# A change to a kernel

A Trainium2 kernel in Tile for eight cores. Each change is traced through the code before it is run; then its result is given, and at the end why.

## The inputs

From the reference program:

~~~python
kernel_name = 'mk_seq_postln_d2_jaxref_r8_26dfa7'
~~~

The reference program's inputs, by name, type and shape, before any split over the cores:

~~~text
L0_attn_x: bfloat16 [16, 256, 128]
L0_attn_gamma: bfloat16 [128]
L0_attn_w_qkv: bfloat16 [128, 3072]
L0_attn_w_out: bfloat16 [1024, 128]
L0_attn_pm_k: bfloat16 [16, 16, 64]
L0_attn_pm_v: bfloat16 [16, 16, 64]
L0_ffn_w_gate: bfloat16 [352, 128]
L0_ffn_w_up: bfloat16 [352, 128]
L0_ffn_w_down: bfloat16 [128, 352]
L1_attn_emb_weight: bfloat16 [32, 16]
L1_attn_qkv_w: bfloat16 [3072, 128]
L1_attn_o_w: bfloat16 [128, 1024]
L1_ffn_gate_w: bfloat16 [16, 128]
L1_ffn_expert_bias: bfloat16 [16]
L1_ffn_w_gate: bfloat16 [16, 128, 128]
L1_ffn_w_up: bfloat16 [16, 128, 128]
L1_ffn_w_down: bfloat16 [16, 128, 128]
L1_ffn_shared_gate_w: bfloat16 [128, 128]
L1_ffn_shared_up_w: bfloat16 [128, 128]
L1_ffn_shared_down_w: bfloat16 [128, 128]
~~~

## The kernel

This version passes the check below.

~~~python
import numpy as np
import ml_dtypes
import concourse.bass as bass
import concourse.tile as tile
from concourse import mybir
F32 = mybir.dt.float32
BF16 = mybir.dt.bfloat16
F16 = mybir.dt.float16
I32 = mybir.dt.int32
ACT = mybir.ActivationFunctionType
ALU = mybir.AluOpType
AX = mybir.AxisListType
_EDGES = [0, 1, 2, 3, 4, 5, 6, 7, 8, 12, 16, 23, 32, 46, 64, 91]
MAGIC = float(1.5 * 2.0 ** 22)
def input_shard_spec():
    return {"L0_attn_x": (("core_a", "core_b", "hbm"), None, None)}
def _bucket_onehot():
    oh = np.zeros((32, 512), np.float32)
    for m in range(511):
        rel = 255 - m
        b = int(np.searchsorted(_EDGES, abs(rel), side="right")) - 1
        oh[b + (16 if rel > 0 else 0), m] = 1.0
    return oh
def kernel(tc, ins, outs):
    nc = tc.nc
    out = outs[0]
    bf = lambda a: a.astype(ml_dtypes.bfloat16)
    with (
        tc.sbuf_pool(name="const", bufs=1) as cp,
        tc.sbuf_pool(name="work", bufs=2) as wp,
        tc.psum_pool(name="ps_a", bufs=3) as ps_a,
        tc.psum_pool(name="ps_m", bufs=1) as ps_m,
        tc.psum_pool(name="ps_y", bufs=1) as ps_y,
    ):
        def load(eng, shape, src, name, dt=BF16):
            t = cp.tile(shape, dt, name=name)
            eng.dma_start(out=t[:], in_=src)
            return t
        def inline(arr, name):
            return nc.inline_tensor(bf(np.ascontiguousarray(arr, dtype=np.float32)), name="c_" + name)
        with tc.block(schedule_with_timeline_sim=True):
            x0 = load(nc.sync, [128, 4, 128], ins["L0_attn_x"].rearrange("b (u p) d -> p (b u) d", p=128), "x0")
            ident = load(nc.sync, [128, 128], inline(np.eye(128), "ident")[:, :], "ident")
            gamma = load(nc.sync, [128, 1], ins["L0_attn_gamma"].rearrange("(p o) -> p o", o=1), "gamma")
            wqkv0 = cp.tile([128, 3072], BF16, name="wqkv0")
            for c in range(3):
                nc.scalar.dma_start(out=wqkv0[:, c * 1024:(c + 1) * 1024],
                                    in_=ins["L0_attn_w_qkv"][:, c * 1024:(c + 1) * 1024])
            kk, qq = np.meshgrid(np.arange(128) % 64, np.arange(64), indexing="ij")
            cmask = load(nc.sync, [128, 64], inline(np.where(kk <= qq, 0.0, -240000.0), "mask")[:, :], "cmask")
            hm = (np.arange(128)[:, None] // 16 == np.arange(8)[None, :]).astype(np.float32)
            par = ((np.arange(128)[:, None] // 16) % 2 == np.arange(2)[None, :]).astype(np.float32)
            hmt = load(nc.sync, [128, 10], inline(np.concatenate([hm, par], 1), "hm")[:, :], "hmt")
            pmk = load(nc.sync, [128, 2, 64], ins["L0_attn_pm_k"].rearrange("(g h) p d -> (h p) g d", g=2), "pmk")
            pmv = cp.tile([128, 2, 65], BF16, name="pmv")
            nc.vector.memset(pmv[:], 1.0)
            nc.sync.dma_start(out=pmv[:, :, 0:64], in_=ins["L0_attn_pm_v"].rearrange("(g h) p d -> (h p) g d", g=2))
            wout0 = load(nc.sync, [128, 8, 128], ins["L0_attn_w_out"].rearrange("(i p) d -> p i d", p=128), "wout0")
            NW = 6 * 128 + 352
            wq_nat = cp.tile([128, NW], BF16, name="wq_nat")
            nc.vector.memset(wq_nat[:, 256:384], 0.0)
            nc.vector.memset(wq_nat[:, 640:768], 0.0)
            for j, k in enumerate(("L0_ffn_w_gate", "L0_ffn_w_up")):
                v = wq_nat[:, j * 384:(j + 1) * 384].rearrange("p (c d) -> p c d", c=3)
                nc.sync.dma_start(out=v[:, 0:2, :], in_=ins[k][0:256, :].rearrange("(c p) d -> p c d", p=128))
                nc.sync.dma_start(out=v[0:96, 2, :], in_=ins[k][256:352, :])
            nc.sync.dma_start(out=wq_nat[:, 768:], in_=ins["L0_ffn_w_down"][:, :])
            emb = load(nc.sync, [32, 16], ins["L1_attn_emb_weight"][:, :], "emb")
            oh = load(nc.sync, [32, 512], inline(_bucket_onehot(), "oh")[:, :], "oh")
            flip = load(nc.sync, [128, 128], inline(np.eye(128)[::-1], "flip")[:, :], "flip")
            ebias = load(nc.sync, [128, 16], ins["L1_ffn_expert_bias"][:].partition_broadcast(128), "ebias")
            wqkv1 = cp.tile([128, 1, 3072], BF16, name="wqkv1")
            nc.sync.dma_start_transpose(out=wqkv1[:], in_=ins["L1_attn_qkv_w"][:, :])
            ow1 = cp.tile([128, 8, 128], BF16, name="ow1")
            nc.sync.dma_start_transpose(out=ow1[:], in_=ins["L1_attn_o_w"][:, :])
            gwT = cp.tile([128, 1, 16], BF16, name="gwT")
            nc.sync.dma_start_transpose(out=gwT[:], in_=ins["L1_ffn_gate_w"][:, :])
            w1 = {}
            for k in ("gate", "up", "down"):
                t = cp.tile([128, 1, 2176], BF16, name="w1" + k)
                nc.sync.dma_start_transpose(out=t[:, :, 0:2048],
                                            in_=ins["L1_ffn_w_" + k].rearrange("e i d -> (e i) d"))
                nc.sync.dma_start_transpose(out=t[:, :, 2048:2176], in_=ins["L1_ffn_shared_%s_w" % k][:, :])
                w1[k] = t
            mhalf = cp.tile([128, 4], F32, name="mhalf")
            nc.gpsimd.memset(mhalf[:], -0.5)
            shift = cp.tile([128, 1], F32, name="shift")
            nc.gpsimd.memset(shift[:], -5.0)
            ident32 = cp.tile([128, 128], F32, name="ident32")
            nc.vector.tensor_copy(out=ident32[:], in_=ident[:])
            ident16 = cp.tile([128, 128], F16, name="ident16")
            nc.vector.tensor_copy(out=ident16[:], in_=ident[:])
            gam32 = cp.tile([128, 1], F32, name="gam32")
            nc.vector.tensor_copy(out=gam32[:], in_=gamma[:])
            recs = cp.tile([128, 2, 64], F32, name="recs")
            Vh, Vl, VA1, cpad, QKh, QKl, QK1 = [], [], [], [], [], [], []
            for b in range(2):
                t = cp.tile([128, 2, 16, 65], F16, name="Vh%d" % b)
                nc.gpsimd.memset(t[:, :, :, 64:65], 1.0)
                Vh.append(t)
                t = cp.tile([128, 2, 16, 65], F16, name="Vl%d" % b)
                nc.gpsimd.memset(t[:, :, :, 64:65], 0.0)
                Vl.append(t)
                VA1.append(Vh[b])
                QKh.append(cp.tile([128, 8, 2, 256], F16, name="qkh%d" % b))
                t = cp.tile([128, 2, 128], BF16, name="cpad%d" % b)
                nc.gpsimd.memset(t[:], 0.0)
                cpad.append(t)
            IDS = {F32: ident32, F16: ident16, BF16: ident}
            cnt = [0]
            def evac(o, a):
                cnt[0] += 1
                if cnt[0] % 2 == 0:
                    nc.vector.tensor_copy(out=o, in_=a)
                else:
                    nc.scalar.copy(out=o, in_=a)
            def quant(src, dst, nb, tag, pool_eng=None, y=None, m=None):
                e2 = pool_eng or nc.vector
                n = nb * 16
                am = wp.tile([128, nb], F32, name="q_am" + tag)
                sc = wp.tile([128, nb], F32, name="q_sc" + tag)
                ri = wp.tile([128, nb], F32, name="q_ri" + tag)
                y = wp.tile([128, n], F32, name="q_y" + tag, bufs=1)[:] if y is None else y
                m = wp.tile([128, n], F32, name="q_m" + tag, bufs=1)[:] if m is None else m
                blk = lambda a: a.rearrange("p (b k) -> p b k", k=16)
                bc = lambda a: a.unsqueeze(2).to_broadcast([128, nb, 16])
                nc.vector.tensor_reduce(out=am[:], in_=blk(src), axis=AX.X, op=ALU.max, apply_absolute_value=True)
                nc.vector.tensor_scalar(out=sc[:], in0=am[:], scalar1=1.0 / 6.0, scalar2=1e-12, op0=ALU.mult, op1=ALU.max)
                nc.vector.tensor_scalar(out=ri[:], in0=sc[:], scalar1=float(1 + 2.0 ** -22), scalar2=None, op0=ALU.mult)
                nc.vector.reciprocal(out=ri[:], in_=ri[:])
                e2.tensor_tensor(out=blk(y), in0=blk(src), in1=bc(ri[:]), op=ALU.mult)
                nc.vector.tensor_scalar(out=m.bitcast(I32), in0=y.bitcast(I32), scalar1=0x7F800000, scalar2=None,
                                        op0=ALU.bitwise_and)
                nc.vector.tensor_scalar(out=m, in0=m, scalar1=1.0, scalar2=MAGIC, op0=ALU.max, op1=ALU.mult)
                e2.tensor_tensor(out=y, in0=y, in1=m, op=ALU.add)
                e2.tensor_tensor(out=y, in0=y, in1=m, op=ALU.subtract)
                e2.tensor_tensor(out=blk(dst), in0=blk(y), in1=bc(sc[:]), op=ALU.mult)
            def ln_tile(b):
                return wp.tile([128, 2, 128], F32, name="ln_r%d" % b, bufs=1)
            def ln_finish(b, r, dst):
                st = wp.tile([128, 2, 6], F32, name="ln_st%d" % b, bufs=1)
                mv = wp.tile([128, 2, 2], F32, name="ln_mv%d" % b, bufs=1)
                for t in range(2):
                    nc.vector.bn_stats(out=st[:, t, :], in_=r[:, t, :])
                    nc.vector.bn_aggr(out=mv[:, t, :], in_=st[:, t, :])
                nc.vector.tensor_scalar(out=mv[:, :, 1:2], in0=mv[:, :, 1:2], scalar1=1e-5, scalar2=None, op0=ALU.add)
                nc.gpsimd.tensor_tensor(out=mv[:, :, 1:2], in0=mv[:, :, 1:2], in1=mhalf[:, 0:2].unsqueeze(2), op=ALU.pow)
                for t in range(2):
                    nc.vector.tensor_scalar(out=dst[:, t, :], in0=r[:, t, :], scalar1=mv[:, t, 0:1],
                                            scalar2=mv[:, t, 1:2], op0=ALU.subtract, op1=ALU.mult)
            def transpose2(src, dt):
                ps = ps_m.tile([128, 256], dt, name="mm")
                for t in range(2):
                    nc.tensor.transpose(ps[:, t * 128:(t + 1) * 128], src[:, t, :], IDS[dt][:])
                return ps
            ss = cp.tile([128, 4], F32, name="ss")
            def rms():
                sq = wp.tile([128, 4, 128], F32, name="Ppm", bufs=1)
                nc.vector.tensor_tensor(out=sq[:], in0=x0[:], in1=x0[:], op=ALU.mult)
                nc.vector.tensor_reduce(out=ss[:], in_=sq[:], axis=AX.X, op=ALU.add)
                nc.vector.tensor_scalar(out=ss[:], in0=ss[:], scalar1=1.0 / 128, scalar2=1e-6, op0=ALU.mult, op1=ALU.add)
                nc.gpsimd.tensor_tensor(out=ss[:], in0=ss[:], in1=mhalf[:], op=ALU.pow)
            pmkT = cp.tile([128, 2, 128], F16, name="pmkT")
            pmvb = cp.tile([128, 2, 8, 65], BF16, name="pmvb")
            def setup_pm():
                pmz = wp.tile([128, 2, 2, 64], BF16, name="pmz", bufs=1)
                nc.gpsimd.tensor_tensor(out=pmz[:], in0=pmk[:].unsqueeze(2).to_broadcast([128, 2, 2, 64]),
                                        in1=hmt[:, 8:10].unsqueeze(1).unsqueeze(3).to_broadcast([128, 2, 2, 64]), op=ALU.mult)
                ps = ps_m.tile([128, 256], BF16, name="mm")
                for g in range(2):
                    nc.tensor.transpose(ps[:, g * 128:(g + 1) * 128], pmz[:, g].rearrange("p a d -> p (a d)"), ident[:])
                nc.scalar.copy(out=pmkT[:].rearrange("p g m -> p (g m)"), in_=ps[:])
                for g in range(2):
                    nc.gpsimd.tensor_tensor(out=pmvb[:, g], in0=pmv[:, g].unsqueeze(1).to_broadcast([128, 8, 65]),
                                            in1=hmt[:, 0:8].unsqueeze(2).to_broadcast([128, 8, 65]), op=ALU.mult)
            def proj(w, parts, put_qk, put_v):
                last = len(parts) - 1
                for i in range(4):
                    ps = ps_a.tile([128, 2, 2, 256], F32, name="a")
                    for k in range(2):
                        for j in range(2):
                            for u, xT in enumerate(parts):
                                c = j * 1024 + (2 * i + k) * 128
                                nc.tensor.matmul(ps[:, k, j, :], w[:, c:c + 128], xT[:],
                                                 start=(u == 0 and j == 0), stop=(u == last), skip_group_check=True)
                    put_qk(i, ps[:])
                    yield 0.6 * len(parts)
                for t in range(2):
                    ps = ps_a.tile([128, 2, 512], F32, name="a")
                    for c in range(2):
                        for u, xT in enumerate(parts):
                            nc.tensor.matmul(ps[:, c, :], xT[:, t * 128:(t + 1) * 128], w[:, 2048 + c * 512:2048 + (c + 1) * 512],
                                             start=(u == 0), stop=(u == last))
                    put_v(t, ps[:].rearrange("p c (h d) -> p (c h) d", h=8))
                    yield 0.6 * len(parts)
            def l0_attn(b):
                ts = slice(2 * b, 2 * b + 2)
                hb = wp.tile([128, 2, 128], F32, name="hb32%d" % b, bufs=1)
                for t in range(2):
                    nc.vector.tensor_scalar(out=hb[:, t, :], in0=x0[:, 2 * b + t, :], scalar1=ss[:, 2 * b + t:2 * b + t + 1],
                                            scalar2=None, op0=ALU.mult)
                ps = transpose2(hb, F32)
                hhi = wp.tile([128, 256], F16, name="hhi%d" % b, bufs=1)
                hlo = wp.tile([128, 256], F16, name="hlo%d" % b, bufs=1)
                nc.scalar.mul(out=hhi[:], in_=ps[:], mul=gam32[:])
                nc.vector.scalar_tensor_tensor(out=hlo[:], in0=ps[:], scalar=gam32[:], in1=hhi[:], op0=ALU.mult, op1=ALU.subtract)
                yield 1.0
                if b == 0:
                    setup_pm()
                qkh = QKh[b]
                qkl = wp.tile([128, 8, 2, 256], F16, name="qkl%d" % b, bufs=1)
                def put_qk(i, ps):
                    nc.scalar.copy(out=qkh[:, 2 * i:2 * i + 2], in_=ps)
                    nc.vector.tensor_tensor(out=qkl[:, 2 * i:2 * i + 2], in0=ps, in1=qkh[:, 2 * i:2 * i + 2], op=ALU.subtract)
                def put_v(t, ps):
                    nc.scalar.copy(out=Vh[b][:, t, :, 0:64], in_=ps)
                    nc.vector.tensor_tensor(out=Vl[b][:, t, :, 0:64], in0=ps, in1=Vh[b][:, t, :, 0:64], op=ALU.subtract)
                yield from proj(wqkv0[:], (hhi, hlo), put_qk, put_v)
                Ppm = wp.tile([128, 2, 256], F32, name="Ppm", bufs=1)
                Pph = wp.tile([128, 2, 256], BF16, name="Pph%d" % b, bufs=1)
                Ppl = wp.tile([128, 2, 256], BF16, name="Ppl%d" % b, bufs=1)
                sp = ps_m.tile([128, 2, 256], F32, name="mm")
                for u, q in enumerate((qkh, qkl)):
                    for g in range(2):
                        for i in range(4):
                            nc.tensor.matmul(sp[32 * i:32 * i + 32, g, :], pmkT[:, g, 32 * i:32 * i + 32], q[:, 4 * g + i, 0, :],
                                             start=(u == 0 and g == 0), stop=(u == 1), tile_position=(0, 32 * i), skip_group_check=True)
                nc.scalar.activation(out=Ppm[:], in_=sp[:], func=ACT.Exp, scale=0.125)
                nc.vector.tensor_copy(out=Pph[:], in_=Ppm[:])
                nc.gpsimd.tensor_tensor(out=Ppl[:], in0=Ppm[:], in1=Pph[:], op=ALU.subtract)
                yield 0.6
                res = ln_tile(b)
                for t in range(2):
                    an = wp.tile([128, 2, 512], F32, name="an%d" % b, bufs=1)
                    sp = ps_a.tile([128, 2, 8, 64], F32, name="a")
                    for a in range(2):
                        nc.tensor.matmul(sp[:, a], ident[:], cmask[:].unsqueeze(1).to_broadcast([128, 8, 64]),
                                         start=True, stop=True, skip_group_check=True)
                    for kq, (kk_, qq_) in enumerate(((qkh, qkh), (qkl, qkh), (qkh, qkl))):
                        for i in range(8):
                            for w in range(2):
                                for a in range(2):
                                    pr = slice(64 * a, 64 * a + 64)
                                    tw = slice(t * 128 + w * 64, t * 128 + w * 64 + 64)
                                    nc.tensor.matmul(sp[64 * w:64 * w + 64, a, i, :], kk_[pr, i, 1, tw], qq_[pr, i, 0, tw],
                                                     start=False, stop=True, skip_group_check=True)
                    P = wp.tile([128, 2, 8, 64], F32, name="P%d" % b, bufs=1)
                    Ph = wp.tile([128, 2, 8, 64], BF16, name="Ph%d" % b, bufs=1)
                    Pl = wp.tile([128, 2, 8, 64], BF16, name="Pl%d" % b, bufs=1)
                    nc.scalar.activation(out=P[:], in_=sp[:], func=ACT.Exp, scale=0.125)
                    nc.vector.tensor_copy(out=Ph[:], in_=P[:])
                    nc.gpsimd.tensor_tensor(out=Pl[:], in0=P[:], in1=Ph[:], op=ALU.subtract)
                    yield 2.0
                    for r in range(2):
                        op = ps_a.tile([128, 2, 512], F32, name="a")
                        for u, pm in enumerate((Pph, Ppl)):
                            for w in range(2):
                                for hg in range(2):
                                    tw = slice(t * 128 + w * 64, t * 128 + w * 64 + 64)
                                    nc.tensor.matmul(op[64 * hg:64 * hg + 64, w, 0:260], pm[:, hg, tw],
                                                     pmvb[:, hg, 4 * r:4 * r + 4, :].rearrange("p h d -> p (h d)"),
                                                     start=(u == 0), stop=True, skip_group_check=True)
                        for pu, vu in ((Ph, Vh[b]), (Ph, Vl[b]), (Pl, Vh[b])):
                            for j in range(4):
                                for w in range(2):
                                    for hg in range(2):
                                        h = 8 * hg + 4 * r + j
                                        kr = slice(64 * w, 64 * w + 64)
                                        nc.tensor.matmul(op[64 * hg:64 * hg + 64, w, 65 * j:65 * j + 65],
                                                         pu[kr, h % 2, h // 2, :], vu[kr, t, h, :],
                                                         start=False, stop=True, skip_group_check=True)
                        ov = op[:, :, 0:260].rearrange("p w (h d) -> p w h d", h=4)
                        o0 = b * 32 + t * 16 + r * 8
                        rv = recs[:, 0, o0:o0 + 8].rearrange("p (w h) -> p w h", w=2)
                        nc.vector.reciprocal(out=rv.unsqueeze(3), in_=ov[:, :, :, 64:65])
                        nc.vector.tensor_tensor(out=an[:, :, r * 256:(r + 1) * 256].rearrange("p w (h d) -> p w h d", h=4),
                                                in0=ov[:, :, :, 0:64], in1=rv.unsqueeze(3).to_broadcast([128, 2, 4, 64]),
                                                op=ALU.mult)
                        yield 1.5
                    ps = ps_a.tile([128, 4, 2, 2, 64], F32, name="a")
                    for j in range(4):
                        for w in range(2):
                            nc.tensor.transpose(ps[:, j, :, w, :], an[:, w, j * 128:(j + 1) * 128], ident32[:])
                    hi = wp.tile([128, 4, 2, 2, 64], F16, name="aThi%d" % b, bufs=1)
                    lo = wp.tile([128, 4, 2, 2, 64], F16, name="aTlo%d" % b, bufs=1)
                    nc.scalar.copy(out=hi[:], in_=ps[:])
                    nc.vector.tensor_tensor(out=lo[:], in0=ps[:], in1=hi[:], op=ALU.subtract)
                    yield 1.5
                    yps = ps_y.tile([128, 128], F32, name="y")
                    for j in range(4):
                        for hg in range(2):
                            for u, aT in enumerate((hi, lo)):
                                nc.tensor.matmul(yps[:], aT[:, j, hg].rearrange("p w q -> p (w q)"), wout0[:, 4 * hg + j, :],
                                                 start=(j == 0 and hg == 0 and u == 0), stop=(j == 3 and hg == 1 and u == 1))
                    nc.vector.tensor_tensor(out=res[:, t, :], in0=yps[:], in1=x0[:, 2 * b + t], op=ALU.add)
                    yield 1.0
                x1 = cp.tile([128, 2, 128], F32, name="x1_%d" % b)
                ln_finish(b, res, x1)
                X[b] = x1
                yield 1.5
            WS, XS = 64.0, 16.0
            wguh = cp.tile([128, 2, 352], F16, name="wguh")
            wgul = cp.tile([128, 2, 352], F16, name="wgul")
            wdT = cp.tile([128, 3, 128], F16, name="wdT")
            G_bias = cp.tile([128, 16, 384], BF16, name="G_bias")
            def setup_ffn0():
                for j in range(3):
                    c0, n = (j * 384, 384) if j < 2 else (768, 352)
                    wq_q = wp.tile([128, 384], F32, name="wq_q", bufs=1)
                    quant(wq_nat[:, c0:c0 + n], wq_q[:, 0:n], n // 16, "w%d" % (j // 2), pool_eng=nc.gpsimd)
                    yield 3.0
                    ps = ps_m.tile([128, 512], F32, name="mm")
                    for c in range(3):
                        k = 128 if (c < 2 or j < 2) else 96
                        nc.tensor.transpose(ps[0:k, c * 128:(c + 1) * 128], wq_q[:, c * 128:c * 128 + k], ident32[:])
                    if j < 2:
                        nc.scalar.mul(out=wguh[:, j, :], in_=ps[:, 0:352], mul=WS)
                        nc.vector.scalar_tensor_tensor(out=wgul[:, j, :], in0=ps[:, 0:352], scalar=WS, in1=wguh[:, j, :],
                                                       op0=ALU.mult, op1=ALU.subtract)
                    else:
                        nc.scalar.copy(out=wdT[:, 0:2, :], in_=ps[:, 0:256].rearrange("p (c d) -> p c d", c=2))
                        nc.scalar.copy(out=wdT[0:96, 2, :], in_=ps[0:96, 256:384])
                    yield 3.0
            def setup_bias():
                tps = ps_m.tile([128, 512], F32, name="mm")
                nc.tensor.matmul(tps[0:16, :], emb[:], oh[:], start=True, stop=True)
                tsb = wp.tile([16, 512], BF16, name="tsb", bufs=1)
                nc.scalar.mul(out=tsb[:], in_=tps[0:16, :], mul=8.0)
                tdram = nc.dram_tensor("bias_tab", [16, 512], BF16)
                nc.sync.dma_start(out=tdram[:, :], in_=tsb[:])
                base = tdram[:, :]
                yield 1.0
                skew = bass.AP(base.tensor, base.offset, [[1, 128], [512, 16], [1, 384]])
                nc.sync.dma_start(out=G_bias[:], in_=skew)
            def l0_ffn(b):
                x1 = X[b]
                xq = wp.tile([128, 2, 128], F32, name="hb32%d" % b, bufs=1)
                quant(x1[:].rearrange("p t d -> p (t d)"), xq[:].rearrange("p t d -> p (t d)"), 16, "x")
                yield 3.0
                ps = transpose2(xq, F32)
                xqh = wp.tile([128, 256], F16, name="xqh%d" % b, bufs=1)
                xql = wp.tile([128, 256], F16, name="xql%d" % b, bufs=1)
                nc.scalar.mul(out=xqh[:], in_=ps[:], mul=XS)
                nc.vector.scalar_tensor_tensor(out=xql[:], in0=ps[:], scalar=XS, in1=xqh[:], op0=ALU.mult, op1=ALU.subtract)
                yield 1.0
                hf = wp.tile([128, 2, 352], F32, name="hf%d" % b, bufs=1)
                hq = wp.tile([128, 2, 352], F16, name="hq%d" % b, bufs=1)
                for t in range(2):
                    gp = ps_a.tile([128, 2, 512], F32, name="a")
                    for j in range(2):
                        for u, (xx, ww) in enumerate(((xqh, wguh), (xqh, wgul), (xql, wguh))):
                            nc.tensor.matmul(gp[:, j, 0:352], xx[:, t * 128:(t + 1) * 128], ww[:, j, :], start=(u == 0), stop=(u == 2))
                    sg = wp.tile([128, 352], F32, name="sg")
                    nc.scalar.activation(out=sg[:], in_=gp[:, 0, 0:352], func=ACT.Silu, scale=1.0 / (WS * XS))
                    nc.vector.scalar_tensor_tensor(out=hf[:, t, :], in0=gp[:, 1, 0:352], scalar=1.0 / (WS * XS), in1=sg[:],
                                                   op0=ALU.mult, op1=ALU.mult)
                    yield 1.5
                for t in range(2):
                    quant(hf[:, t, :], hq[:, t, :], 22, "h")
                    yield 3.0
                res = ln_tile(b)
                for t in range(2):
                    ps = ps_m.tile([128, 3, 128], F16, name="mm")
                    for c in range(3):
                        n = 128 if c < 2 else 96
                        nc.tensor.transpose(ps[0:n, c, :], hq[:, t, c * 128:c * 128 + n], ident16[:])
                    hqT = wp.tile([128, 3, 128], F16, name="hqT")
                    nc.scalar.copy(out=hqT[:, 0:2, :], in_=ps[:, 0:2, :])
                    nc.scalar.copy(out=hqT[0:96, 2, :], in_=ps[0:96, 2, :])
                    yps = ps_y.tile([128, 128], F32, name="y")
                    for c in range(3):
                        n = 128 if c < 2 else 96
                        nc.tensor.matmul(yps[:], hqT[0:n, c, :], wdT[0:n, c, :], start=(c == 0), stop=(c == 2))
                    nc.vector.tensor_tensor(out=res[:, t, :], in0=yps[:], in1=x1[:, t, :], op=ALU.add)
                    yield 1.0
                x2 = cp.tile([128, 2, 128], F32, name="x2_%d" % b)
                ln_finish(b, res, x2)
                X[b] = x2
                yield 1.5
            def l1_attn(b):
                x2 = X[b]
                x2b = wp.tile([128, 2, 128], F16, name="x2b%d" % b, bufs=1)
                nc.gpsimd.tensor_copy(out=x2b[:], in_=x2[:])
                ps = transpose2(x2b, F16)
                x2T = wp.tile([128, 256], F16, name="xT%d" % b, bufs=1)
                nc.vector.tensor_copy(out=x2T[:], in_=ps[:])
                qk = QKh[b]
                yield 1.0
                yield from proj(wqkv1[:, 0, :], (x2T,), lambda i, ps: evac(qk[:, 2 * i:2 * i + 2], ps),
                                lambda t, ps: evac(VA1[b][:, t, :, 0:64], ps))
                an = Vl[b][:].rearrange("p t h d -> p (t h d)")[:, 0:2048].rearrange("p (t n) -> p t n", t=2)
                for c in range(4):
                    Ps = []
                    for u in range(2):
                        i = 2 * c + u
                        sp = ps_a.tile([128, 2, 512], F32, name="a")
                        for a in range(2):
                            gb = G_bias[:, 2 * i + a, :]
                            rhs = bass.AP(gb.tensor, gb.offset, [list(gb.ap[0]), [128, 2], [1, 256]])
                            nc.tensor.matmul(sp[:, a, :], flip[:], rhs, start=True, stop=True, skip_group_check=True)
                        for k in range(2):
                            kt = 1 - k
                            for a in range(2):
                                pr = slice(64 * a, 64 * a + 64)
                                nc.tensor.matmul(sp[:, a, k * 256:(k + 1) * 256], qk[pr, i, 1, kt * 128:kt * 128 + 128],
                                                 qk[pr, i, 0, :], start=False, stop=True, skip_group_check=True)
                        P = wp.tile([128, 2, 2, 256], F16, name=("Ph%d", "Pl%d", "aTlo%d")[i % 3] % b, bufs=1)
                        nc.scalar.activation(out=P[:].rearrange("p a k q -> p a (k q)"), in_=sp[:], func=ACT.Exp,
                                             scale=0.125, bias=shift[:])
                        Ps.append(P)
                        yield 1.0
                    op = ps_a.tile([128, 2, 512], F32, name="a")
                    for q in range(2):
                        first = True
                        for j in range(4):
                            for k in range(2):
                                kt = 1 - k
                                nc.tensor.matmul(op[:, q, 65 * j:65 * j + 65], Ps[j // 2][:, j % 2, k, q * 128:(q + 1) * 128],
                                                 VA1[b][:, kt, 4 * c + j, :], start=first, stop=(k == 1),
                                                 skip_group_check=True)
                                first = False
                    ov = op[:, :, 0:260].rearrange("p b (h d) -> p b h d", h=4)
                    rv = recs[:, 1, b * 32 + c * 8:b * 32 + c * 8 + 8].rearrange("p (b h) -> p b h", b=2)
                    nc.vector.reciprocal(out=rv.unsqueeze(3), in_=ov[:, :, :, 64:65])
                    nc.vector.tensor_tensor(out=an[:, :, c * 256:(c + 1) * 256].rearrange("p b (h d) -> p b h d", h=4),
                                            in0=ov[:, :, :, 0:64], in1=rv.unsqueeze(3).to_broadcast([128, 2, 4, 64]),
                                            op=ALU.mult)
                    yield 1.0
                res = ln_tile(b)
                for t in range(2):
                    yield 0.5
                    ps = ps_m.tile([128, 1024], F16, name="mm")
                    for i in range(8):
                        nc.tensor.transpose(ps[:, i * 128:(i + 1) * 128], an[:, t, i * 128:(i + 1) * 128], ident16[:])
                    aT = wp.tile([128, 1024], F16, name="aThi%d" % b, bufs=1)
                    evac(aT[:], ps[:])
                    yps = ps_m.tile([128, 128], F32, name="mm")
                    for i in range(8):
                        nc.tensor.matmul(yps[:], aT[:, i * 128:(i + 1) * 128], ow1[:, i, :], start=(i == 0), stop=(i == 7))
                    nc.vector.tensor_tensor(out=res[:, t, :], in0=yps[:], in1=x2[:, t, :], op=ALU.add)
                x3 = cp.tile([128, 2, 128], F32, name="x3_%d" % b)
                ln_finish(b, res, x3)
                X[b] = x3
                yield 1.5
            gwT32 = cp.tile([128, 16], F32, name="gwT32")
            def l1_ffn(b):
                x3 = X[b]
                if b == 0:
                    nc.gpsimd.tensor_copy(out=gwT32[:], in_=gwT[:, 0, :])
                ps = transpose2(x3, F32)
                x3T = wp.tile([128, 256], F16, name="xT%d" % b, bufs=1)
                nc.vector.tensor_copy(out=x3T[:], in_=ps[:])
                x3T32 = wp.tile([128, 256], F32, name="xT32")
                nc.scalar.copy(out=x3T32[:], in_=ps[:])
                gps = ps_m.tile([128, 32], F32, name="mm")
                for t in range(2):
                    nc.tensor.matmul(gps[:, t * 16:(t + 1) * 16], x3T32[:, t * 128:(t + 1) * 128], gwT32[:], start=True, stop=True,
                                     skip_group_check=True)
                sc = wp.tile([128, 2, 16], F32, name="r_sc")
                nc.scalar.activation(out=sc[:].rearrange("p t e -> p (t e)"), in_=gps[:], func=ACT.Tanh, scale=0.5)
                nc.vector.tensor_scalar(out=sc[:], in0=sc[:], scalar1=0.5, scalar2=0.5, op0=ALU.mult, op1=ALU.add)
                se = wp.tile([128, 2, 16], F32, name="r_se")
                nc.vector.tensor_tensor(out=se[:], in0=sc[:], in1=ebias[:].unsqueeze(1).to_broadcast([128, 2, 16]), op=ALU.add)
                m8 = wp.tile([128, 2, 8], F32, name="r_m8")
                rp = wp.tile([128, 2, 16], F32, name="r_rp")
                for t in range(2):
                    nc.vector.max(out=m8[:, t, :], in_=se[:, t, :])
                    nc.vector.match_replace(out=rp[:, t, :], in_to_replace=m8[:, t, :], in_values=se[:, t, :], imm_value=-3.0e38)
                nc.vector.tensor_scalar(out=rp[:], in0=rp[:], scalar1=-1.0e38, scalar2=None, op0=ALU.is_lt)
                nc.vector.tensor_tensor(out=rp[:], in0=rp[:], in1=sc[:], op=ALU.mult)
                rs = wp.tile([128, 2], F32, name="r_rs")
                nc.vector.tensor_reduce(out=rs[:], in_=rp[:], axis=AX.X, op=ALU.add)
                nc.vector.reciprocal(out=rs[:], in_=rs[:])
                nc.vector.tensor_scalar(out=rs[:], in0=rs[:], scalar1=2.826, scalar2=None, op0=ALU.mult)
                nc.vector.tensor_tensor(out=cpad[b][:, :, 0:16], in0=rp[:], in1=rs[:].unsqueeze(2).to_broadcast([128, 2, 16]), op=ALU.mult)
                ps = transpose2(cpad[b], BF16)
                cT = wp.tile([128, 256], BF16, name="cT%d" % b, bufs=1)
                nc.vector.tensor_copy(out=cT[:], in_=ps[:])
                yield 3.0
                yps = (ps_y.tile([128, 2, 128], F32, name="y") if b == 0 else ps_m.tile([128, 2, 128], F32, name="mm"))
                groups = [[16]] + [[2 * g, 2 * g + 1] for g in range(8)]
                for n, es in enumerate(groups):
                    ne = len(es)
                    if n % 2 == 1:
                        cb = ps_a.tile([128, 4, 256], F32, name="a")
                        for k in range(4):
                            e = es[0] + k
                            nc.tensor.matmul(cb[:, k, :], ident[:, e:e + 1].to_broadcast([128, 128]), cT[:], start=(k % 2 == 0), stop=True,
                                             skip_group_check=True)
                        cbs = wp.tile([128, 4, 256], F16, name="cbs%d" % b, bufs=2)
                        nc.scalar.copy(out=cbs[:], in_=cb[:])
                    gu = ps_a.tile([128, 2, 2, 256], F32, name="a")
                    for k, e in enumerate(es):
                        ec = slice(e * 128, (e + 1) * 128)
                        nc.tensor.matmul(gu[:, 0, k, :], w1["gate"][:, 0, ec], x3T[:], start=(k == 0), stop=True, skip_group_check=True)
                        nc.tensor.matmul(gu[:, 1, k, :], w1["up"][:, 0, ec], x3T[:], start=(k == 0), stop=True, skip_group_check=True)
                    sg = wp.tile([128, 2, 256], F16, name="sg1")
                    nc.scalar.activation(out=sg[:, 0:ne], in_=gu[:, 0, 0:ne, :], func=ACT.Silu)
                    hT_ = wp.tile([128, 2, 256], F16, name="hT1")
                    nc.vector.tensor_tensor(out=hT_[:, 0:ne], in0=gu[:, 1, 0:ne, :], in1=sg[:, 0:ne], op=ALU.mult)
                    if es != [16]:
                        h2 = wp.tile([128, 2, 256], F16, name="hT2")
                        k = 2 * ((n - 1) % 2)
                        (nc.gpsimd if n % 3 == 1 else nc.vector).tensor_tensor(out=h2[:], in0=cbs[:, k:k + 2], in1=hT_[:], op=ALU.mult)
                        hT_ = h2
                    for k, e in enumerate(es):
                        for t in range(2):
                            nc.tensor.matmul(yps[:, t, :], hT_[:, k, t * 128:(t + 1) * 128], w1["down"][:, 0, e * 128:(e + 1) * 128],
                                             start=(n == 0 and t == 0), stop=(e == 15), skip_group_check=True)
                    yield 1.0
                res = ln_tile(b)
                nc.vector.tensor_tensor(out=res[:], in0=yps[:], in1=x3[:], op=ALU.add)
                x4 = cp.tile([128, 2, 128], BF16, name="x4_%d" % b)
                ln_finish(b, res, x4)
                X[b] = x4
                yield 1.5
            def gather(b, every):
                x4 = X[b]
                ev = every[:, b]
                with tc.collective(replica_groups=[list(range(8))], shared_outs=[ev], sems=1) as cc:
                    (recv,) = cc.sems
                    inc = cc.remote_dma_broadcast_einops(ev, x4[:].rearrange("p t d -> p (t d)"), remote_sem=recv,
                                                         repeat="R p f -> S p R f")
                    cc.wait_inc(recv, inc, acquire=[ev])
                ev = ev.rearrange("p r (u d) -> p r u d", u=2)
                ov = out.rearrange("(r b) (u p) d -> b p r u d", b=2, p=128)[b]
                nc.sync.dma_start(out=ov[:, :, 0], in_=ev[:, :, 0])
                nc.scalar.dma_start(out=ov[:, :, 1], in_=ev[:, :, 1])
            X = [None, None]
            LAG = 3.0
            def chain(*gens):
                for g, a in gens:
                    yield from g(*a)
            def merge(streams):
                live = [[off, n, g] for n, (g, off) in enumerate(streams)]
                while live:
                    cur = min(live)
                    try:
                        cur[0] += next(cur[2])
                    except StopIteration:
                        live.remove(cur)
            rms()
            merge([(chain((l0_attn, (0,)), (l0_ffn, (0,)), (l1_attn, (0,)), (l1_ffn, (0,))), 0.0),
                   (chain((l0_attn, (1,)), (l0_ffn, (1,)), (l1_attn, (1,)), (l1_ffn, (1,))), LAG),
                   (chain((setup_ffn0, ()), (setup_bias, ())), 12.0)])
        every = wp.tile([128, 2, 8, 256], BF16, name="qkl0", bufs=1)
        for b in range(2):
            gather(b, every)
~~~

## The check

Each version is built for the chip and then run in the instruction-level simulator with its race detector on. The run must end, and the outputs must be finite and agree with the reference within bounds. A version can fail by a data race, a semaphore race, a deadlock, NaN or inf, wrong values, a read of memory that it has not written, or a refusal by the build. The simulator fills memory that was never written with NaN and refuses most reads of bytes that still belong to an earlier tile. Tile gives a tile its slot at its first write; tiles of one tag take their slots in the order in which the code first writes them, while other ready work may be reordered; a deadlock over slots is found when the kernel is built.

## Change 1, to the kernel above

~~~diff
--- before.py
+++ after.py
@@ -527,7 +527,7 @@
                 nc.sync.dma_start(out=ov[:, :, 0], in_=ev[:, :, 0])
                 nc.scalar.dma_start(out=ov[:, :, 1], in_=ev[:, :, 1])
             X = [None, None]
-            LAG = 3.0
+            LAG = 25.0
             def chain(*gens):
                 for g, a in gens:
                     yield from g(*a)
~~~

### Trace

1. The diff has one hunk. `LAG = 3.0` becomes `LAG = 25.0`, the start offset of the batch-1 chain in `merge`. No shape, index or semaphore is edited. What moves is the order in which the two chains write their instructions, and so the order of first writes in shared tags: `"a"` (ps_a, 3 slots), `"mm"` (ps_m, 1), `"y"` (ps_y, 1), and work tags without a batch suffix.

2. How the order is formed. `cur = min(live)` picks the smallest clock and `cur[0] += next(cur[2])` adds the yielded cost, so a segment is written at the clock held before its yield. The index `n` breaks ties, so generators are never compared.

3. Clock of chain 0. `l0_attn`: 1.0, then six proj segments of 1.2 (8.2), 0.6 (8.8), two trips of 2.0+1.5+1.5+1.5+1.0 = 7.5 (23.8), and 1.5, ending at 25.3. `l0_ffn`: 3.0+1.0+1.5+1.5+3.0+3.0 reaches 38.3, where t=0 writes `yps`; t=1 at 39.3; ln at 40.3; end 41.8. `l1_attn`: 1.0, six of 0.6 (46.4), four trips of 3.0 (58.4), 0.5+0.5 (59.4), 1.5, end 60.9. `l1_ffn`: 3.0, so group n is written at 63.9+n, for n = 0..8, and the residual add at 72.9.

4. Does the setup chain still come before its readers? It starts at 12.0: `wguh` j=0 at 15, j=1 at 21, `wdT` at 27, the `G_bias` DMA at 31. Chain 0 reads `wguh` at 29.3, `wdT` at 38.3 and `G_bias` at 46.4. Chain 1 is later still. `setup_pm` and `gwT32` are written under `b == 0`, which now leads by more. This closes on the clocks.

5. Which tiles live across yields in a single-slot tag? `yps = (ps_y.tile([128, 2, 128], F32, name="y") if b == 0 else ...)` in `l1_ffn(0)` is first written at 63.9 (n=0, `start=(n == 0 and t == 0)`) and last read by `in0=yps[:], in1=x3[:]` at 72.9. The one `"y"` slot is held over that span.

6. Does chain 1 write a `"y"` tile inside it? Adding 25 to step 3: `l0_attn(1)` writes its `"y"` tiles at 40.3 and 48.8, `l0_ffn(1)` at 63.3 (t=0) and 64.3 (t=1). The t=0 tile comes before 63.9. The t=1 tile comes after n=0 and before n=1 at 64.9, so its first matmul must wait until the residual add of `l1_ffn(0)`. With LAG 3 the same tiles fell at 41.3 and 42.3, far ahead of 63.9.

7. Can `l1_ffn(0)` still finish while that matmul waits? It needs `"a"` slots for `gu` in every group. Groups n=1, 2, 3 are written at 64.9, 65.9, 66.9 and have no blocked `"a"` tile ahead of them. `l1_attn(1)` starts at 66.8 and its first proj `"a"` tile is written at 67.8. That tile reads `x2T`, which comes from `x2`, from `ln_finish(b, res, x2)`, which reads `res[:, 1]`, which needs the blocked t=1 `yps`.

8. Group n=4 is written at 67.9, after that proj tile in tag `"a"`. First writes of one tag follow code order, so `gu` of n=4 cannot take its slot before the proj tile is first written. The cycle is: proj `"a"` waits for `x2`; `x2` for `"y"` of `l0_ffn(1)` t=1; that `"y"` for the release by `l1_ffn(0)`; that release for groups 4 to 8; group 4's `gu` for the proj `"a"`. Three `"a"` buffers do not help, since the order, not the count, blocks it.

9. Could reordering of ready work free it? Nothing on the cycle is ready, and only the residual add at 72.9 ends the reads of the held `yps`.

10. Among the remaining single-slot places, `"mm"` tiles finish within their segment, except in `l1_ffn(1)`, whose `yps` is first written at 88.9, when chain 0 and setup are done. `Ppm` is written and read inside one segment. Neither adds a fault.

11. Forecast: values and synchronisation would be unaffected, but the slot cycle over `"y"` and `"a"` follows from the fixed emission order on every schedule. It is expected to be met first, at the build, as a deadlock.

Verdict before the run: it deadlocks (chance of passing: 4 in 100).

### Result

The version deadlocked.

~~~text
concourse.bass_interp.DeadlockException: Deadlock detected!
Tile y_1999 (needed by I-2000, InstMatmult from kernel.py::373) is waiting for a slot of tag 'y' (without tag= or offset=, a tile's tag is its name) of pool 'ps_y' (bufs=1); all of that tag's slots are held by y_1982.
If the tiles on a line above must be live at the same time, raise bufs= for their tag or give some of them another tag.
Core 0, ins I-2001, InstMatmult from kernel.py::373 deadlocked waiting for instruction I-2000, InstMatmult from kernel.py::373 to start in instruction I-2001
Core 0, ins I-2002, InstMatmult from kernel.py::373 deadlocked waiting for instruction I-2001, InstMatmult from kernel.py::373 to start in instruction I-2002
Core 0, ins I-2003, InstTensorTensor from kernel.py::374 deadlocked waiting for instruction I-2002, InstMatmult from kernel.py::373 to complete in instruction I-2003
Core 0, ins I-2031, InstBNStats from kernel.py::144 deadlocked waiting for instruction I-2003, InstTensorTensor from kernel.py::374 to complete in instruction I-2031
Core 0, ins I-2032, InstBNStatsAggregate from kernel.py::145 deadlocked waiting for instruction I-2031, InstBNStats from kernel.py::144 to complete in instruction I-2032
Core 0, ins I-2033, InstTensorScalarPtr from kernel.py::146 deadlocked waiting for instruction I-2032, InstBNStatsAggregate from kernel.py::145 to complete in instruction I-2033
Core 0, ins I-2034, InstTensorTensor from kernel.py::147 deadlocked waiting for instruction I-2032, InstBNStatsAggregate from kernel.py::145 to complete in instruction I-2034
Core 0, ins I-2034, InstTensorTensor from kernel.py::147 deadlocked waiting for instruction I-2033, InstTensorScalarPtr from kernel.py::146 to complete in instruction I-2034
Core 0, ins I-2035, InstTensorScalarPtr from kernel.py::149 deadlocked waiting for instruction I-2034, InstTensorTensor from kernel.py::147 to complete in instruction I-2035
Core 0, ins I-2036, InstTensorScalarPtr from kernels/t
~~~

## Trying a fix

Steps 5 to 8 hold the fault. The waiting y_1999 is the t=1 `yps` of `l0_ffn(1)`; y_1982, which fills `ps_y` (bufs=1), is the accumulator of `l1_ffn(0)`. The short-lived `l0_ffn` tile needs a slot not held across yields: `"mm"`, with `LAG = 25.0` kept.

~~~diff
--- before.py
+++ after.py
@@ -368,5 +368,5 @@
                     nc.scalar.copy(out=hqT[:, 0:2, :], in_=ps[:, 0:2, :])
                     nc.scalar.copy(out=hqT[0:96, 2, :], in_=ps[0:96, 2, :])
-                    yps = ps_y.tile([128, 128], F32, name="y")
+                    yps = ps_m.tile([128, 128], F32, name="mm")
                     for c in range(3):
                         n = 128 if c < 2 else 96
~~~

The last `"y"` tile of `l0_attn(1)` is written at 48.8, so none falls between 63.9 and 72.9. In `l0_ffn` the transposed `ps` is freed by the two copies into `hqT` before `yps` takes `"mm"`, and the residual add frees it in the same segment. The tile fits the one bank already reserved. The long `"mm"` hold of `l1_ffn(1)` starts at 88.9, after every other user. A second cycle is the small remaining risk. Chance of passing: 93 in 100.

The patched version passed the check.

The run confirms that the slot cycle is gone at `LAG = 25.0`; the patched version was not run on a chip. The patch cures the fault. It gives up the overlap of a `yps` with the next `"mm"` transposes. "48.8" should be 47.8, and "not held across yields" is false of `"mm"`: `l1_ffn(1)` holds it from 88.9 to 97.9. The `yps` of `l0_attn` still uses `"y"`, so a larger lag could meet the span.

## Why change 1 failed

The deciding rule is the check's: a tile takes its slot at its first write, and tiles of one tag are first written in code order. The holder of a one-slot tag must therefore be able to finish without anything that depends on the tile waiting for that slot, and without a slot whose turn comes after a tile that does. Before the change, `LAG = 3.0` put the `"y"` tiles of `l0_ffn(1)` at 41.3 and 42.3, before the hold began.

On a chip. The build stops while the instructions are being ordered, so no program exists and nothing reaches a chip.

The trace in hindsight. The forecast was right. Step 6 found the pair and step 8 closed the ring through tag `"a"`.

One number in step 6 is false: "`l0_attn(1)` writes its `"y"` tiles at 40.3 and 48.8". The second comes at 47.8, since one trip is 7.5. It precedes 63.9 either way, so the argument stands. The other clocks of steps 5 to 8 hold on a recount.

The message settles the `"y"` wait and the chain into `ln_finish`. It stops before the `"a"` half, which rests on the order rule and the printed clocks. The patched version passes with that order unchanged and only the `"y"` wait removed, which fits the ring but does not test its `"a"` half alone.

To carry over. When a change shifts the interleave of two streams that share a pool tag, compute at what clock each tile of a one-slot tag is first written and last read, and look for another stream's first write of that tag inside the span. Then check whether the holder's remaining work depends on the blocked tile, or needs a tile of another tag that comes in code order after one that depends on it.
